# A change to a kernel

A Trainium2 kernel in raw Bass. Each change is traced through the code before it is run; then its result is given, and at the end why.

## The inputs

From the reference program:

~~~python
kernel_name = 'mk_decoder_postln_d1_seqx_r4_9efbc7'
~~~

The reference program's inputs, by name, type and shape:

~~~text
x: float32 [16, 128, 512]
ctx_2048: float32 [16, 128, 512]
mask_BxS2_bk0: bool [16, 128]
L0_attn_W_dbc: float32 [160, 512]
L0_attn_b_dbc: float32 [160]
L0_attn_W_dt: float32 [512, 128]
L0_attn_b_dt: float32 [512]
L0_attn_A_log: float32 [512, 16]
L0_attn_D: float32 [512]
L0_ffn_factors: float32 [8, 512, 512]
L0_ffn_bias: float32 [512]
~~~

## The kernel

This version passes the check below. Parts that the changes do not touch are left out, as marked.

~~~python
from contextlib import ExitStack
# ... lines 2 to 7 stand in the diff
AX_X = mybir.AxisListType.X
P = 128
NT = 16
D = 512
C = D // P
S = 16
R = 128
RANK = 8
G = 4
NG = NT // G
W = G * P
Q = 4
U = Q * C
IT = S // Q
# ... lines 22 to 28 stand in the diff
FSCALE = float(RANK) ** -0.5
def at_least(eng, sem, value):
    if isinstance(value, int) and value <= 0:
        return
# ... lines 33 to 39 stand in the diff
            return stack.enter_context(nc.sbuf_tensor(name, list(shape), dt))
        def ps(name, *shape):
            return stack.enter_context(nc.psum_tensor(name, list(shape), F32))
# ... lines 43 to 58 stand in the diff
        best_sb = sb("best_sb", P, NT)
        valid_sb = sb("valid_sb", P, NT)
        F_sb = sb("F_sb", P, C, D)
        fac_sb = sb("fac_sb", P, RANK, D)
        x_in = sb("x_in", P, D)
        xT_in = sb("xT_in", P, C, P)
        xd_sb = sb("xd_sb", P, G, C, P)
        lo_sb = sb("lo_sb", P, P)
        bc_sb = sb("bc_sb", P, 2 * S)
        ct_sb = sb("ct_sb", S, P)
        sp_sb = sb("sp_sb", P, D)
        delta_t = sb("delta_t", P, C, P)
        delta_sb = sb("delta_sb", P, 2, C, G, P)
        dx_sb = sb("dx_sb", P, 2, G, D)
        B_sb = sb("B_sb", P, NG, S, G)
        C_sb = sb("C_sb", P, Q, W)
        prod_sb = sb("prod_sb", P, Q, G, D)
        a_sb = sb("a_sb", P, RA, G, P)
        h_sb = sb("h_sb", P, RH, W)
        z1_sb = sb("z1_sb", P, G, D)
        x1_sb = sb("x1_sb", P, D)
        x1T_sb = sb("x1T_sb", P, C, P)
        ctx_in = sb("ctx_in", P, D)
        ctxT_in = sb("ctxT_in", P, C, P)
# ... lines 83 to 85 left out
        pT_sb = sb("pT_sb", P, P)
        x2_sb = sb("x2_sb", P, D)
        x2T_sb = sb("x2T_sb", P, C, P)
        o_sb = sb("o_sb", P, D)
# ... lines 90 to 100 left out
        y_ps = ps("y_ps", P, G, D)
        pj_ps = ps("pj_ps", P, D)
        at_ps = ps("at_ps", P, D)
        weights_in, consts_in, alog_in, x_loaded, xT_loaded = map(
            sem, ("weights_in", "consts_in", "alog_in", "x_loaded", "xT_loaded"))
# ... lines 106 to 114 stand in the diff
        abs_done, spexp_done, spln_done, delta_ready, dT_ready, dx_ready, xd_ready = map(
            sem, ("abs_done", "spexp_done", "spln_done", "delta_ready", "dT_ready", "dx_ready", "xd_ready"))
        prod_ready, a_ready, bx_ready, h_ready, hc_ready, y_added = map(
            sem, ("prod_ready", "a_ready", "bx_ready", "h_ready", "hc_ready", "y_added"))
        skip_added, z1_by_dve, z1_by_act = map(sem, ("skip_added", "z1_by_dve", "z1_by_act"))
        st_done = [sem(f"st{n}_done") for n in range(3)]
        mv_done = [sem(f"mv{n}_done") for n in range(3)]
        ve_done = [sem(f"ve{n}_done") for n in range(3)]
        rstd_done = [sem(f"rstd{n}_done") for n in range(3)]
        x1_ready, x1T_ready, x1T_copied, scores_ready, masked, max_done, nmx_ready, p_ready = map(
            sem, ("x1_ready", "x1T_ready", "x1T_copied", "scores_ready", "masked", "max_done", "nmx_ready",
                  "p_ready"))
        rs_done, rv_done, pn_ready, pT_ready, pT_copied, z2_ready, nmr_ready, x2_ready = map(
# ... lines 128 to 134 stand in the diff
                eng.sem_inc(waits_carried, 1)
        block = stack.enter_context(nc.Block())
        def run_iterations(eng, iteration):
            for g in range(NG):
# ... lines 139 to 141 left out
                last = IT - 1 if g == NG - 1 else IT
                with eng.Fori(len(peeled), last) as j:
                    iteration(g, j)
                if g == NG - 1:
                    iteration(g, IT - 1)
# ... lines 147 to 158 stand in the diff
        def _(sp):
            sp.dma_start(WdbcT_sb[:, :, :], WdbcT.rearrange("(c p) n -> p c n", p=P)).then_inc(weights_in, 16)
            sp.dma_start(WdtT_sb[:, :], WdtT).then_inc(weights_in, 16)
            def load_tile(t):
                at_least_alone(sp, lo_ready, t)
                at_least_alone(sp, xd_ready, t)
                sp.dma_start(xT_in[:, :, :], xT[one(t), :, :, :].rearrange("a p c n -> p (a c) n")
                             ).then_inc(xT_loaded, 16)
                at_least_alone(sp, dx_ready, t)
                sp.dma_start(x_in[:, :], x[one(t), :, :].rearrange("a p d -> p (a d)")).then_inc(x_loaded, 16)
            def store_projection(g, tile, t):
                at_least_alone(sp, ct_copied, t + 1)
                sp.dma_start(cT[g, :, one(tile), :].rearrange("s a n -> s (a n)"), ct_sb[:, :]
                             ).then_inc(ct_stored, 16)
            def store_delta(g, tile, t):
                at_least_alone(sp, delta_ready, t + 1)
                at_least_alone(sp, a_ready, GU * (g - 1))
                sp.dma_start(delta_sb[:, g % 2, :, one(tile), :].rearrange("p c a n -> p c (a n)"),
                             delta_t[:, :, :]).then_inc(delta_stored, 16)
            def load_C(i, q, stored):
                at_least_alone(sp, ct_stored, 16 * stored)
                at_least_alone(sp, hc_ready, U * (i - 1) + C * (q + 1))
# ... lines 181 to 189 stand in the diff
            store_projection(0, 0, 0)
            store_delta(0, 0, 0)
            with sp.Fori(1, G) as t:
# ... lines 193 to 197 left out
            def iteration(g, j):
                i = IT * g + j
                if has_projection(g):
                    load_tile(i + G)
                if g == 0:
                    at_least_alone(sp, fsum_ready, j)
# ... lines 204 to 219 stand in the diff
                if more:
                    load_C(i + 1, 0, i + G + 1 if has_projection(g) else NT)
                if has_projection(g):
# ... lines 223 to 226 left out
            def store_out(t):
                at_least_alone(sp, o_ready, t + 1)
                sp.dma_start(out[one(t), :, :].rearrange("a p d -> p (a d)"), o_sb[:, :]).then_inc(out_stored, 16)
            run_iterations(sp, iteration)
            def tail_tile(t, first=False):
                at_least_alone(sp, scores_ready, t)
                sp.dma_start(ctxT_in[:, :, :], ctxT[one(t), :, :, :].rearrange("a p c n -> p (a c) n")
                             ).then_inc(ctxT_loaded, 16)
                at_least_alone(sp, z2_ready, t)
                sp.dma_start(ctx_in[:, :], ctx[one(t), :, :].rearrange("a p d -> p (a d)")
                             ).then_inc(ctx_loaded, 16)
                store_out(t - 1)
            tail_tile(NT - G - 1)
            with sp.Fori(NT - G, NT) as t:
                tail_tile(t)
            store_out(NT - 1)
            sp.wait_ge(out_stored, 16 * NT)
        @block.gpsimd
        def _(pool):
            nc.gpsimd.memset(ones_sb[:, :], 1.0).then_inc(ones_ready, 1)
            nc.gpsimd.memset(mhalf_sb[:, :], -0.5).then_inc(mhalf_ready, 1)
            pool.wait_ge(mhalf_ready, 1)
            pool.wait_ge(D1_ready, 1)
            def store_B(g, tile, t):
                at_least(pool, bc_copied, t + 1)
                nc.gpsimd.tensor_copy(B_sb[:, g, :, one(tile)].rearrange("p s a -> p (s a)"), bc_sb[:, 0:S]
                                      ).then_inc(b_stored, 1)
            def scale_x(g, tile, t):
                at_least(pool, xT_loaded, 16 * (t + 1))
                at_least(pool, skip_added, g)
                nc.gpsimd.tensor_tensor(xd_sb[:, one(tile), :, :].rearrange("p a c n -> p (a c) n"), xT_in[:, :, :],
                                        D1_sb[:, :].rearrange("p (c a) -> p c a", a=1).to_broadcast((P, C, P)),
                                        ALU.mult).then_inc(xd_ready, 1)
            def rstd(n, t):
                at_least(pool, ve_done[n], t + 1)
                nc.gpsimd.tensor_tensor(rstd_sb[:, n:n + 1], ve_sb[:, n:n + 1], mhalf_sb[:, :], ALU.pow
                                        ).then_inc(rstd_done[n], 1)
# ... lines 264 to 267 left out
                store_B(0, t, t)
            def iteration(g, j):
                i = IT * g + j
# ... lines 271 to 282 stand in the diff
                    h = h_sb[:, u % RH, :]
                    nc.gpsimd.tensor_tensor(h, h, C_sb[:, u // C, :], ALU.mult).then_inc(hc_ready, 1)
                    if has_projection(g) and u == 2:
# ... lines 286 to 288 left out
                if g == 0:
                    at_least(pool, fsum_copied, j + 1)
                    diag = F_sb[:, :, :].rearrange("p c d -> p (c d)")
                    diag = diag[:, bass.ds(j * (D + P), P)] if not isinstance(j, int) else diag[:, j * (D + P):j * (D + P) + P]
# ... lines 293 to 305 stand in the diff
            act.wait_ge(consts_in, 16 * N_CONSTS)
            nc.scalar.activation(A_sb[:, :, :], A_sb[:, :, :], ACT.Exp).then_inc(A_exp, 1)
            def copy_lo(t):
                at_least(act, lo_ready, t + 1)
                nc.scalar.activation(lo_sb[:, :], pj_ps[:, 0:R], ACT.Identity, bias=blo_sb[:, :])
                at_least(act, b_stored, t)
                nc.scalar.activation(bc_sb[:, :], pj_ps[:, R:R + 2 * S], ACT.Copy).then_inc(bc_copied, 1)
            def sp_abs(t):
                at_least(act, z_ready, t + 1)
                nc.scalar.activation(sp_sb[:, :], pj_ps[:, :], ACT.Abs).then_inc(abs_done, 1)
# ... lines 316 to 318 left out
            def sp_ln(t):
                at_least(act, spexp_done, t + 1)
                nc.scalar.activation(sp_sb[:, :], sp_sb[:, :], ACT.Ln, bias=1.0).then_inc(spln_done, 1)
# ... lines 322 to 329 left out
            def product(half, n, q, b, slot_count):
# ... lines 331 to 333 left out
                scale = scale[:, n * G + b:n * G + b + 1] if isinstance(n, int) else scale[:, bass.ds(n * G + b, 1)]
                src = dx_sb[:, half, b, :] if isinstance(half, int) else dx_sb[:, one(half), b, :].rearrange("p a d -> p (a d)")
                nc.scalar.activation(prod_sb[:, q, b, :], src, ACT.Copy, scale=scale).then_inc(prod_ready, 1)
            def x1T_copy(t):
                at_least(act, x1T_ready, t + 1)
                nc.scalar.activation(x1T_sb[:, :, :].rearrange("p c n -> p (c n)"), at_ps[:, :], ACT.Copy
                                     ).then_inc(x1T_copied, 1)
            def probs(t):
                at_least(act, nmx_ready, t + 1)
                nc.scalar.activation(p_sb[:, :], sc_sb[:, :], ACT.Exp, bias=nmx_sb[:, :], accum_out=sum_sb[:, :]
                                     ).then_inc(p_ready, 1)
            def pT_copy(t):
                at_least(act, pT_ready, t + 1)
                nc.scalar.activation(pT_sb[:, :], at_ps[:, 0:P], ACT.Copy).then_inc(pT_copied, 1)
            def x2_norm(t):
                at_least(act, nmr_ready, t + 1)
                nc.scalar.activation(x2_sb[:, :], at_ps[:, :], ACT.Identity, bias=nmr_sb[:, :],
                                     scale=rstd_sb[:, 1:2]).then_inc(x2_ready, 1)
            def x2T_copy(t):
                at_least(act, x2T_ready, t + 1)
                nc.scalar.activation(x2T_sb[:, :, :].rearrange("p c n -> p (c n)"), at_ps[:, :], ACT.Copy
                                     ).then_inc(x2T_copied, 1)
            def z1_copy(g, b):
                at_least(act, y_added, GU * (g + 1))
                at_least(act, x1_ready, G * g)
                nc.scalar.activation(z1_sb[:, b, :], y_ps[:, b, :], ACT.Copy).then_inc(z1_by_act, 1)
            act.wait_ge(dx_ready, G)
            act.wait_ge(b_stored, G)
            for b in range(G):
                product(0, 0, 0, b, 0)
            act.wait_ge(A_ready, 1)
            act.wait_ge(zeroed, 1)
            def iteration(g, j):
                i = IT * g + j
                tile = attention_tile(g, j)
                last = g == NG - 1 and isinstance(j, int) and j == IT - 1
                if isinstance(j, int) and j == 0:
                    act.wait_ge(delta_stored, 16 * G * (g + 1))
                for u in range(U):
# ... lines 373 to 376 left out
                    A_col = A_sb[:, c, s:s + 1] if isinstance(s, int) else A_sb[:, c, one(s)]
                    nc.scalar.activation(a_sb[:, u % RA, :, 1:], delta_sb[:, g % 2, c, :, 1:], ACT.Exp, scale=A_col
                                         ).then_inc(a_ready, 1)
                    if q < Q - 1:
# ... lines 381 to 416 stand in the diff
            def tail_tile(t):
                x1T_copy(t)
                probs(t)
# ... lines 420 to 428 stand in the diff
        def _(pe):
# ... lines 430 to 468 stand in the diff
                project(t)
            def x1_transpose(t):
                at_least(pe, x1_ready, t + 1)
                at_least(pe, o_ready, t)
                for c in range(C):
                    last = transpose(at_ps[:, c * P:(c + 1) * P], x1_sb[:, c * P:(c + 1) * P])
                last.then_inc(x1T_ready, 1)
            def scores(t):
                at_least(pe, x1T_copied, t + 1)
                at_least(pe, ctxT_loaded, 16 * (t + 1))
                for c in range(C):
                    last = nc.tensor.matmul(at_ps[:, 0:P], x1T_sb[:, c, :], ctxT_in[:, c, :], start=c == 0,
                                            stop=c == C - 1)
                last.then_inc(scores_ready, 1)
# ... lines 483 to 495 stand in the diff
                    last = transpose(at_ps[:, c * P:(c + 1) * P], x2_sb[:, c * P:(c + 1) * P])
# ... lines 497 to 504 stand in the diff
            def unit_bx(g, j, u):
                i = IT * g + j
# ... lines 507 to 510 left out
                for b in range(G):
                    last = transpose(bx_ps[:, u % 2, b * P:(b + 1) * P], prod_sb[:, q, b, c * P:(c + 1) * P])
                last.then_inc(bx_ready, 1)
            def unit_y(k, u):
                at_least(pe, hc_ready, k + 1)
                c = u % C
                for b in range(G):
                    last = transpose(y_ps[:, b, c * P:(c + 1) * P], h_sb[:, u % RH, b * P:(b + 1) * P], start=False)
                last.then_inc(y_added, 1)
            def skip(g):
                at_least(pe, z1_by_dve, 2 * g)
                at_least(pe, z1_by_act, 2 * g)
                at_least(pe, xd_ready, G * (g + 1))
                for b in range(G):
                    for c in range(C):
                        last = transpose(y_ps[:, b, c * P:(c + 1) * P], xd_sb[:, b, c, :], start=c == 0)
                last.then_inc(skip_added, 1)
            def iteration(g, j):
                i = IT * g + j
                tile = attention_tile(g, j)
                for u in range(U):
                    unit_bx(g, j, u)
                    k = U * i + u - LAG
                    if isinstance(j, int) and j == 0 and u == LAG:
                        skip(g)
# ... lines 536 to 548 stand in the diff
                        if r == 0:
                            at_least(pe, fac_loaded, 16 * (j + 1))
                            at_least(pe, fsum_copied, j)
                        last = nc.tensor.matmul(at_ps[:, :], ident_sb[:, :], fac_sb[:, r, :], start=r == 0,
# ... lines 553 to 574 stand in the diff
            def tail_tile(t):
# ... lines 576 to 581 stand in the diff
                    ffn(t, c)
            tail_tile(NT - G - 1)
            with pe.Fori(NT - G, NT) as t:
# ... lines 585 to 593 stand in the diff
                                    ).then_inc(neg_ready, 1)
            dve.wait_ge(neg_ready, 1)
            nc.vector.reduce_max(best_sb[:, :], neg_sb[:, :].rearrange("p (b n) -> p b n", n=P), AX_X
                                 ).then_inc(best_ready, 1)
            dve.wait_ge(best_ready, 1)
            nc.vector.tensor_scalar(valid_sb[:, :], best_sb[:, :], 0.0, None, ALU.is_ge).then_inc(valid_ready, 1)
            dve.wait_ge(valid_ready, 1)
            def copy_ct(t):
                at_least(dve, ct_ready, t + 1)
                at_least(dve, ct_stored, 16 * t)
                nc.vector.tensor_copy(ct_sb[:, :], pj_ps[0:S, 0:P]).then_inc(ct_copied, 1)
            def softplus_end(t):
                at_least(dve, spln_done, t + 1)
                at_least(dve, delta_stored, 16 * t)
                nc.vector.scalar_tensor_tensor(delta_t[:, :, :].rearrange("p c n -> p (c n)"), pj_ps[:, :], 0.0,
                                               sp_sb[:, :], ALU.max, ALU.add).then_inc(delta_ready, 1)
            def delta_x(g, tile, t):
                at_least(dve, dT_ready, t + 1)
                at_least(dve, x_loaded, 16 * (t + 1))
                at_least(dve, prod_ready, G * S * (g - 1))
                nc.vector.tensor_tensor(dx_sb[:, g % 2, one(tile), :].rearrange("p a d -> p (a d)"), pj_ps[:, :],
                                        x_in[:, :], ALU.mult).then_inc(dx_ready, 1)
# ... lines 616 to 622 left out
            def stats(n, src, t):
                nc.vector.bn_stats(st_sb[:, n, :], src).then_inc(st_done[n], 1)
                at_least_alone(dve, st_done[n], t + 1)
                nc.vector.bn_aggr(mv_sb[:, n, :], st_sb[:, n, :]).then_inc(mv_done[n], 1)
                at_least(dve, mv_done[n], t + 1)
# ... lines 628 to 635 stand in the diff
                nc.vector.tensor_scalar(x1_sb[:, :], z1_sb[:, one(place), :].rearrange("p a d -> p (a d)"),
                                        mv_sb[:, 0, 0:1], rstd_sb[:, 0:1], ALU.subtract, ALU.mult
                                        ).then_inc(x1_ready, 1)
            def mask_and_max(t):
                at_least(dve, scores_ready, t + 1)
                neg = neg_sb[:, t * P:(t + 1) * P] if isinstance(t, int) else neg_sb[:, bass.ds(t * P, P)]
                nc.vector.scalar_tensor_tensor(sc_sb[:, :], at_ps[:, 0:P], SCALE, neg, ALU.mult, ALU.add
                                               ).then_inc(masked, 1)
                at_least(dve, masked, t + 1)
                nc.vector.reduce_max(mx_sb[:, :], sc_sb[:, :], AX_X).then_inc(max_done, 1)
                at_least(dve, max_done, t + 1)
                nc.vector.tensor_scalar(nmx_sb[:, :], mx_sb[:, :], -1.0, None, ALU.mult).then_inc(nmx_ready, 1)
            def normalise_probs(t):
                at_least(dve, p_ready, t + 1)
                nc.vector.reciprocal(rs_sb[:, :], sum_sb[:, :]).then_inc(rs_done, 1)
                at_least(dve, rs_done, t + 1)
                nc.vector.tensor_tensor(rv_sb[:, :], rs_sb[:, :], valid_sb[:, one(t)], ALU.mult).then_inc(rv_done, 1)
                at_least(dve, rv_done, t + 1)
                nc.vector.tensor_scalar(pn_sb[:, :], p_sb[:, :], rv_sb[:, :], None, ALU.mult).then_inc(pn_ready, 1)
            def z2_stats(t):
                at_least(dve, z2_ready, t + 1)
                stats(1, at_ps[:, :], t)
            def z2_shift(t):
                at_least(dve, rstd_done[1], t + 1)
                nc.vector.scalar_tensor_tensor(nmr_sb[:, :], mv_sb[:, 1, 0:1], -1.0, rstd_sb[:, 1:2], ALU.mult,
                                               ALU.mult).then_inc(nmr_ready, 1)
            def z3_stats(t):
                at_least(dve, z3_ready, t + 1)
                stats(2, at_ps[:, :], t)
            def z3_norm(t):
                at_least(dve, rstd_done[2], t + 1)
                at_least(dve, out_stored, 16 * t)
                nc.vector.tensor_scalar(o_sb[:, :], at_ps[:, :], mv_sb[:, 2, 0:1], rstd_sb[:, 2:3], ALU.subtract,
                                        ALU.mult).then_inc(o_ready, 1)
            def z1_copy(g, b):
                at_least(dve, y_added, GU * (g + 1))
                at_least(dve, x1_ready, G * g)
                nc.vector.tensor_copy(z1_sb[:, b, :], y_ps[:, b, :]).then_inc(z1_by_dve, 1)
            def iteration(g, j):
                i = IT * g + j
                tile = attention_tile(g, j)
                for u in range(U):
                    k = U * i + u
                    at_least(dve, a_ready, k + 1)
                    at_least(dve, bx_ready, k + 1)
                    at_least(dve, y_added, k - RH + 1)
# ... lines 682 to 718 stand in the diff
                z2_shift(t)
# ... lines 720 to 732 stand in the diff
    import concourse.bacc as bacc
    from concourse import mybir as mb
    from concourse.bass_utils import run_bass_kernel_spmd
    def channels_first(v):
        v = np.asarray(v).transpose(0, 2, 1).reshape(NT, C, P, P)
        return np.ascontiguousarray(v.transpose(0, 2, 1, 3))
    b_dbc = np.asarray(L0_attn_b_dbc)
    arrays = {
        "x": np.asarray(x),
        "xT": channels_first(x),
        "ctx": np.asarray(ctx_2048),
        "ctxT": channels_first(ctx_2048),
# ... lines 745 to 757 stand in the diff
    nc = bacc.Bacc("TRN2", target_bir_lowering=False, num_devices=1)
    args = {n: nc.dram_tensor(f"in_{n}", v.shape, mb.dt.from_np(v.dtype), kind="ExternalInput").ap()
            for n, v in arrays.items()}
    cT = nc.dram_tensor("c_spread", (NG, S, G, P), F32, kind="Internal").ap()
    out = nc.dram_tensor("out", (NT, P, D), F32, kind="ExternalOutput").ap()
    decoder_layer(nc, cT=cT, out=out, **args)
    r = run_bass_kernel_spmd(nc, [{f"in_{n}": v for n, v in arrays.items()}], core_ids=[0])
    return r.results[0]["out"]
~~~

## The check

Each version is built for the chip and then run in the instruction-level simulator with its race detector on. The run must end, and the outputs must be finite and agree with the reference within bounds. A version can fail by a data race, a semaphore race, a deadlock, NaN or inf, wrong values, a read of memory that it has not written, or a refusal by the build. The simulator fills memory that was never written with NaN and refuses most reads of bytes that still belong to an earlier tile.

## Change 1, to the kernel above

~~~diff
--- before.py
+++ after.py
@@ -2,6 +2,7 @@
 import concourse.bass as bass
 from concourse import mybir
 F32 = mybir.dt.float32
+BF16 = mybir.dt.bfloat16
 U8 = mybir.dt.uint8
 ACT = mybir.ActivationFunctionType
 ALU = mybir.AluOpType
@@ -22,7 +23,11 @@
 GU = S * C
 RA = 8
 RH = 8
-LAG = 4
+LAG = 5
+PARTS = 3
+KB = 32 * PARTS
+NB = D + 2 * S + P
+LEAD = 3
 EPS = 1e-5
 BIG = 1e30
 SCALE = float(D) ** -0.5
@@ -33,7 +38,7 @@
     eng.wait_ge(sem, value)
 def one(i):
     return bass.ds(i, 1)
-def decoder_layer(nc, x, xT, ctx, ctxT, mask, WdbcT, b_lo, b_bc, WdtT, b_dt, A_log, Dv, factors, bias, ident, sel4,
+def decoder_layer(nc, x, xT, ctx, ctxT, mask, WdbcT, b_lo, row_biases, WdtT, b_dt, A_log, Dv, factors, ident, sel4,
                   cT, out):
     with ExitStack() as stack:
         def sb(name, *shape, dt=F32):
@@ -43,16 +48,18 @@
         def sem(name):
             return stack.enter_context(nc.semaphore(name))
         ident_sb = sb("ident_sb", P, P)
-        sel_sb = sb("sel_sb", C, D)
+        sel_raw = sb("sel_raw", KB, D)
+        sel_sb = sb("sel_sb", KB, D, dt=BF16)
         WdbcT_sb = sb("WdbcT_sb", P, C, R + 2 * S)
         WdtT_sb = sb("WdtT_sb", P, D)
         blo_sb = sb("blo_sb", P, 1)
-        bbc_sb = sb("bbc_sb", 1, 2 * S)
-        bdt_sb = sb("bdt_sb", C, P)
         A_sb = sb("A_sb", P, C, S)
         D1_sb = sb("D1_sb", P, C)
-        bias_sb = sb("bias_sb", 1, D)
-        ones_sb = sb("ones_sb", 1, P)
+        raw_sb = sb("raw_sb", KB, NB)
+        rest_sb = sb("rest_sb", KB, NB)
+        part_sb = sb("part_sb", KB, NB, dt=BF16)
+        biases_sb = sb("biases_sb", KB, NB, dt=BF16)
+        ones_sb = sb("ones_sb", KB, P, dt=BF16)
         mhalf_sb = sb("mhalf_sb", P, 1)
         mask_sb = sb("mask_sb", P, NT * P, dt=U8)
         neg_sb = sb("neg_sb", P, NT * P)
@@ -106,9 +113,10 @@
         ctx_loaded, ctxT_loaded, fac_loaded = map(sem, ("ctx_loaded", "ctxT_loaded", "fac_loaded"))
         C_loaded = [sem(f"C{q}_loaded") for q in range(Q)]
         ct_stored, delta_stored, out_stored = map(sem, ("ct_stored", "delta_stored", "out_stored"))
-        zeroed, A_exp, A_ready, D1_ready, neg_ready, best_ready, valid_ready, ones_ready, mhalf_ready = map(
+        zeroed, A_exp, A_ready, D1_ready, neg_ready, best_ready, valid_ready, ones_ready, mhalf_ready, raw_zeroed, sel_ready = map(
             sem, ("zeroed", "A_exp", "A_ready", "D1_ready", "neg_ready", "best_ready", "valid_ready", "ones_ready",
-                  "mhalf_ready"))
+                  "mhalf_ready", "raw_zeroed", "sel_ready"))
+        biases_in, bias_step, biases_ready = map(sem, ("biases_in", "bias_step", "biases_ready"))
         fsum_ready, fsum_copied, F_ready = map(sem, ("fsum_ready", "fsum_copied", "F_ready"))
         lo_ready, bc_copied, b_stored, ct_ready, ct_copied, z_ready = map(
             sem, ("lo_ready", "bc_copied", "b_stored", "ct_ready", "ct_copied", "z_ready"))
@@ -128,7 +136,7 @@
             sem, ("rs_done", "rv_done", "pn_ready", "pT_ready", "pT_copied", "z2_ready", "nmr_ready", "x2_ready"))
         x2T_ready, x2T_copied, z3_ready, o_ready = map(sem, ("x2T_ready", "x2T_copied", "z3_ready", "o_ready"))
         waits_carried = sem("waits_carried")
-        N_WEIGHTS, N_CONSTS = 2, 9
+        N_WEIGHTS, N_CONSTS, N_BIASES = 2, 5, 3 * PARTS
         def at_least_alone(eng, sem, value):
             at_least(eng, sem, value)
             if not isinstance(value, int):
@@ -147,12 +155,11 @@
         def has_projection(g):
             return g < NG - 1
         def attention_tile(g, j):
-            i = IT * g + j
             if g == 0 or (g == 1 and isinstance(j, int) and j == 0):
                 return None
-            if isinstance(j, int) and j == 0:
-                return i - 5, G - 1
-            return i - 5, j - 1
+            return IT * g + j - G - 1
+        def prepares_x1(g):
+            return g > 0
         def finishes_tile(g, j):
             return attention_tile(g, j) is not None and not (g == 1 and isinstance(j, int) and j == 1)
         @block.sync
@@ -181,9 +188,12 @@
                 flat = cT.rearrange("g s b n -> (g s) (b n)")
                 sp.dma_start(C_sb[:, q, :], flat[one(Q * i + q), :].to_broadcast((P, W))).then_inc(C_loaded[q], 16)
             load_tile(0)
-            for dst, src in ((blo_sb[:, :], b_lo), (bbc_sb[:, :], b_bc), (bdt_sb[:, :], b_dt), (sel_sb[:, :], sel4),
-                             (D1_sb[:, :], Dv), (bias_sb[:, :], bias),
-                             (ident_sb[:, :], ident),
+            sp.wait_ge(raw_zeroed, 2)
+            for row in range(0, KB, 32):
+                for dst, src in ((raw_sb[row:row + 1, 0:D + 2 * S], row_biases), (raw_sb[row:row + C, D + 2 * S:NB], b_dt),
+                                 (sel_raw[row:row + C, :], sel4)):
+                    sp.dma_start(dst, src).then_inc(biases_in, 16)
+            for dst, src in ((blo_sb[:, :], b_lo), (D1_sb[:, :], Dv), (ident_sb[:, :], ident),
                              (A_sb[:, :, :], A_log.rearrange("(c p) s -> p c s", p=P)),
                              (mask_sb[:, :], mask.to_broadcast((P, NT * P)))):
                 sp.dma_start(dst, src).then_inc(consts_in, 16)
@@ -204,16 +214,16 @@
                     rows = factors[:, bass.ds(j * P, P), :] if not isinstance(j, int) else factors[:, j * P:(j + 1) * P, :]
                     sp.dma_start(fac_sb[:, :, :], rows.rearrange("r p e -> p r e")).then_inc(fac_loaded, 16)
                 tile = attention_tile(g, j)
-                if tile:
-                    at_least_alone(sp, scores_ready, tile[0])
-                    sp.dma_start(ctxT_in[:, :, :], ctxT[one(tile[0]), :, :, :].rearrange("a p c n -> p (a c) n")
+                if tile is not None:
+                    at_least_alone(sp, scores_ready, tile)
+                    sp.dma_start(ctxT_in[:, :, :], ctxT[one(tile), :, :, :].rearrange("a p c n -> p (a c) n")
                                  ).then_inc(ctxT_loaded, 16)
-                    at_least_alone(sp, z2_ready, tile[0])
-                    sp.dma_start(ctx_in[:, :], ctx[one(tile[0]), :, :].rearrange("a p d -> p (a d)")
+                    at_least_alone(sp, z2_ready, tile)
+                    sp.dma_start(ctx_in[:, :], ctx[one(tile), :, :].rearrange("a p d -> p (a d)")
                                  ).then_inc(ctx_loaded, 16)
                 load_C(i, Q - 1, 0)
-                if tile and finishes_tile(g, j):
-                    store_out(tile[0] - 1)
+                if tile is not None and finishes_tile(g, j):
+                    store_out(tile - 1)
                 if has_projection(g):
                     store_projection(g + 1, j, i + G)
                 more = not (g == NG - 1 and isinstance(j, int) and j == IT - 1)
@@ -271,12 +281,12 @@
                 tile = attention_tile(g, j)
                 for u in range(U):
                     k = U * i + u
-                    if tile and u == 1:
-                        rstd(0, tile[0])
-                    if tile and u == 9:
-                        rstd(1, tile[0])
-                    if tile and finishes_tile(g, j) and u == 0:
-                        rstd(2, tile[0] - 1)
+                    if tile is not None and finishes_tile(g, j) and u == 0:
+                        rstd(2, tile - 1)
+                    if tile is not None and u == 8:
+                        rstd(1, tile)
+                    if prepares_x1(g) and u == 13:
+                        rstd(0, i - G)
                     if u % C == 0:
                         at_least(pool, C_loaded[u // C], 16 * (i + 1))
                     at_least(pool, h_ready, k + 1)
@@ -293,13 +303,11 @@
                     nc.gpsimd.tensor_tensor(diag, diag, ident_sb[:, :], ALU.add).then_inc(F_ready, 1)
             run_iterations(pool, iteration)
             rstd(2, NT - G - 2)
-            def tail_tile(t):
-                rstd(0, t)
-                rstd(1, t)
-                rstd(2, t)
-            tail_tile(NT - G - 1)
+            rstd(1, NT - G - 1)
+            rstd(2, NT - G - 1)
             with pool.Fori(NT - G, NT) as t:
-                tail_tile(t)
+                for n in range(3):
+                    rstd(n, t)
         @block.scalar
         def _(act):
             nc.scalar.preload_act_table_set("natural_log_exp_and_others")
@@ -381,36 +389,36 @@
                         product(g % 2, Q * i + q + 1, q + 1, c, U * (i - 1) + C * (q + 2))
                     elif not last:
                         if c == 0 and has_projection(g):
-                            at_least(act, dx_ready, i + G + 1)
-                            at_least(act, b_stored, i + G + 1)
+                            at_least(act, dx_ready, (i + 1) // IT * IT + G)
+                            at_least(act, b_stored, (i + 1) // IT * IT + G)
                         half = ((i + 1) // IT) % 2 if isinstance(j, int) else (
                             (g % 2) if not has_projection(g) else (j + 1 + IT * g) // IT % 2)
                         product(half, Q * (i + 1), 0, c, U * i + C)
                     if has_projection(g):
-                        if u == 2:
+                        if u == LEAD + 1:
                             copy_lo(i + G)
-                        if u == 5:
+                        if u == LEAD + 5:
                             sp_abs(i + G)
-                        if u == 6:
+                        if u == LEAD + 6:
                             sp_exp(i + G)
-                        if u == 7:
+                        if u == LEAD + 7:
                             sp_ln(i + G)
-                    if g == 0 and u == 12:
+                    if g == 0 and u == LEAD + 9:
                         at_least(act, fsum_ready, j + 1)
                         nc.scalar.activation(F_sb[:, one(j), :].rearrange("p a d -> p (a d)"), at_ps[:, :], ACT.Copy,
                                              scale=FSCALE).then_inc(fsum_copied, 1)
-                    if tile:
-                        if u == 3:
-                            x1T_copy(tile[0])
-                        if u == 5:
-                            probs(tile[0])
-                        if u == 8:
-                            pT_copy(tile[0])
-                        if u == 10:
-                            x2_norm(tile[0])
-                        if u == 11:
-                            x2T_copy(tile[0])
-                    if g > 0 and isinstance(j, int) and j == 0 and u == LAG:
+                    if tile is not None:
+                        if u == LEAD:
+                            x1T_copy(tile)
+                        if u == LEAD + 3:
+                            probs(tile)
+                        if u == LEAD + 6:
+                            pT_copy(tile)
+                        if u == LEAD + 9:
+                            x2_norm(tile)
+                        if u == LEAD + 11:
+                            x2T_copy(tile)
+                    if g > 0 and isinstance(j, int) and j == 0 and u == LAG + 2:
                         z1_copy(g - 1, 2)
                         z1_copy(g - 1, 3)
             run_iterations(act, iteration)
@@ -420,9 +428,9 @@
                 pT_copy(t)
                 x2_norm(t)
                 x2T_copy(t)
-            tail_tile(NT - G - 1)
             z1_copy(NG - 1, 2)
             z1_copy(NG - 1, 3)
+            tail_tile(NT - G - 1)
             with act.Fori(NT - G, NT) as t:
                 tail_tile(t)
         @block.tensor
@@ -430,39 +438,47 @@
             pe.wait_ge(weights_in, 16 * N_WEIGHTS)
             pe.wait_ge(consts_in, 16 * N_CONSTS)
             pe.wait_ge(ones_ready, 1)
+            pe.wait_ge(biases_ready, PARTS)
+            pe.wait_ge(sel_ready, 1)
             def transpose(dst, src, start=True):
                 return nc.tensor.matmul(dst, src, ident_sb[:, :], start=start, stop=True, is_transpose=True,
                                         skip_group_check=True)
-            def proj_lo(t):
+            def proj_bc(t):
                 at_least(pe, xT_loaded, 16 * (t + 1))
                 at_least(pe, dx_ready, t)
+                nc.tensor.matmul(pj_ps[:, R:R + 2 * S], ones_sb[:, :], biases_sb[:, D:D + 2 * S], start=True,
+                                 stop=False)
                 for c in range(C):
-                    nc.tensor.matmul(pj_ps[:, 0:R], WdbcT_sb[:, c, 0:R], xT_in[:, c, :], start=c == 0, stop=c == C - 1)
-                nc.tensor.matmul(pj_ps[:, R:R + 2 * S], ones_sb[:, :], bbc_sb[:, :], start=True, stop=False)
+                    nc.tensor.matmul(pj_ps[:, R:R + 2 * S], xT_in[:, c, :], WdbcT_sb[:, c, R:R + 2 * S], start=False,
+                                     stop=c == C - 1)
+            def proj_lo(t):
                 for c in range(C):
-                    last = nc.tensor.matmul(pj_ps[:, R:R + 2 * S], xT_in[:, c, :], WdbcT_sb[:, c, R:R + 2 * S],
-                                            start=False, stop=c == C - 1)
+                    last = nc.tensor.matmul(pj_ps[:, 0:R], WdbcT_sb[:, c, 0:R], xT_in[:, c, :], start=c == 0,
+                                            stop=c == C - 1)
                 last.then_inc(lo_ready, 1)
             def proj_ct(t):
                 at_least(pe, bc_copied, t + 1)
                 transpose(pj_ps[0:S, 0:P], bc_sb[:, S:2 * S]).then_inc(ct_ready, 1)
-            def proj_z(t):
-                at_least(pe, ct_copied, t + 1)
-                nc.tensor.matmul(pj_ps[:, :], bdt_sb[:, :], sel_sb[:, :], start=True, stop=False,
-                                 skip_group_check=True)
-                for c in range(C):
+            def proj_z(t, chunks):
+                if 0 in chunks:
+                    at_least(pe, ct_copied, t + 1)
+                    nc.tensor.matmul(pj_ps[:, :], biases_sb[:, D + 2 * S:NB], sel_sb[:, :], start=True, stop=False,
+                                     skip_group_check=True)
+                for c in chunks:
                     last = nc.tensor.matmul(pj_ps[:, c * P:(c + 1) * P], WdtT_sb[:, c * P:(c + 1) * P], lo_sb[:, :],
                                             start=False, stop=c == C - 1, skip_group_check=True)
-                last.then_inc(z_ready, 1)
+                if C - 1 in chunks:
+                    last.then_inc(z_ready, 1)
             def proj_dT(t):
                 at_least(pe, delta_ready, t + 1)
                 for c in range(C):
                     last = transpose(pj_ps[:, c * P:(c + 1) * P], delta_t[:, c, :])
                 last.then_inc(dT_ready, 1)
             def project(t):
+                proj_bc(t)
                 proj_lo(t)
                 proj_ct(t)
-                proj_z(t)
+                proj_z(t, range(C))
                 proj_dT(t)
             project(0)
             with pe.Fori(1, G) as t:
@@ -483,13 +499,14 @@
             def p_transpose(t):
                 at_least(pe, pn_ready, t + 1)
                 transpose(at_ps[:, 0:P], pn_sb[:, :]).then_inc(pT_ready, 1)
+            def residual(t):
+                at_least(pe, pT_copied, t + 1)
+                for c in range(C):
+                    transpose(at_ps[:, c * P:(c + 1) * P], x1T_sb[:, c, :], start=c == 0)
             def readout(t):
-                at_least(pe, pT_copied, t + 1)
                 at_least(pe, ctx_loaded, 16 * (t + 1))
-                nc.tensor.matmul(at_ps[:, :], pT_sb[:, :], ctx_in[:, :], start=True, stop=False, skip_group_check=True)
-                for c in range(C):
-                    last = transpose(at_ps[:, c * P:(c + 1) * P], x1T_sb[:, c, :], start=False)
-                last.then_inc(z2_ready, 1)
+                nc.tensor.matmul(at_ps[:, :], pT_sb[:, :], ctx_in[:, :], start=False, stop=True, skip_group_check=True
+                                 ).then_inc(z2_ready, 1)
             def x2_transpose(t):
                 at_least(pe, x2_ready, t + 1)
                 for c in range(C):
@@ -497,8 +514,9 @@
                 last.then_inc(x2T_ready, 1)
             def ffn(t, c):
                 if c == 0:
+                    pe.wait_ge(F_ready, C)
                     at_least(pe, x2T_copied, t + 1)
-                    nc.tensor.matmul(at_ps[:, :], ones_sb[:, :], bias_sb[:, :], start=True, stop=False)
+                    nc.tensor.matmul(at_ps[:, :], ones_sb[:, :], biases_sb[:, 0:D], start=True, stop=False)
                 last = nc.tensor.matmul(at_ps[:, :], x2T_sb[:, c, :], F_sb[:, c, :], start=False, stop=c == C - 1)
                 if c == C - 1:
                     last.then_inc(z3_ready, 1)
@@ -536,13 +554,17 @@
                     if not (isinstance(k, int) and k < 0):
                         unit_y(k, (u - LAG) % U)
                     if has_projection(g):
+                        if u == 0:
+                            proj_bc(i + G)
                         if u == 1:
                             proj_lo(i + G)
-                        if u == 3:
+                        if u == 2:
                             proj_ct(i + G)
+                        if u == 4:
+                            proj_z(i + G, range(C // 2))
                         if u == 5:
-                            proj_z(i + G)
-                        if u == 9:
+                            proj_z(i + G, range(C // 2, C))
+                        if u == 8:
                             proj_dT(i + G)
                     if g == 0 and 2 <= u < 2 + RANK:
                         r = u - 2
@@ -553,22 +575,21 @@
                                                 stop=r == RANK - 1)
                         if r == RANK - 1:
                             last.then_inc(fsum_ready, 1)
-                    if tile:
-                        t = tile[0]
-                        if u == 0 and isinstance(j, int) and (g, j) == (1, 1):
-                            pe.wait_ge(F_ready, C)
-                        if u == 3:
-                            x1_transpose(t)
-                        if u == 4:
-                            scores(t)
+                    if tile is not None:
+                        if u == 0:
+                            x1_transpose(tile)
+                        if u == 2:
+                            scores(tile)
+                        if u == 5:
+                            p_transpose(tile)
+                        if u == 6:
+                            residual(tile)
                         if u == 7:
-                            p_transpose(t)
-                        if u == 8:
-                            readout(t)
-                        if u == 11:
-                            x2_transpose(t)
+                            readout(tile)
+                        if u == 10:
+                            x2_transpose(tile)
                         if u >= 12:
-                            ffn(t, u - 12)
+                            ffn(tile, u - 12)
             run_iterations(pe, iteration)
             for u in range(U - LAG, U):
                 unit_y(GU * NG - U + u, u)
@@ -576,6 +597,7 @@
                 x1_transpose(t)
                 scores(t)
                 p_transpose(t)
+                residual(t)
                 readout(t)
                 x2_transpose(t)
                 for c in range(C):
@@ -585,9 +607,23 @@
                 tail_tile(t)
         @block.vector
         def _(dve):
+            nc.vector.memset(raw_sb[:, :], 0.0).then_inc(raw_zeroed, 1)
+            nc.vector.memset(sel_raw[:, :], 0.0).then_inc(raw_zeroed, 1)
             nc.vector.memset(a_sb[:, :, :, :], 0.0).then_inc(zeroed, 1)
             dve.wait_ge(consts_in, 16 * N_CONSTS)
             nc.vector.tensor_scalar(D1_sb[:, :], D1_sb[:, :], 1.0, None, ALU.add).then_inc(D1_ready, 1)
+            dve.wait_ge(raw_zeroed, 2)
+            dve.wait_ge(biases_in, 16 * N_BIASES)
+            nc.vector.tensor_copy(sel_sb[:, :], sel_raw[:, :]).then_inc(sel_ready, 1)
+            for part in range(PARTS):
+                rest = raw_sb if part == 0 else rest_sb
+                nc.vector.tensor_copy(part_sb[:, :], rest[:, :]).then_inc(bias_step, 1)
+                dve.wait_ge(bias_step, 2 * part + 1)
+                rows = slice(32 * part, 32 * part + 32)
+                nc.vector.tensor_copy(biases_sb[rows, :], part_sb[rows, :]).then_inc(biases_ready, 1)
+                nc.vector.tensor_tensor(rest_sb[:, :], rest[:, :], part_sb[:, :], ALU.subtract).then_inc(bias_step, 1)
+                dve.wait_ge(bias_step, 2 * part + 2)
+                dve.wait_ge(biases_ready, part + 1)
             dve.wait_ge(A_exp, 1)
             nc.vector.tensor_scalar(A_sb[:, :, :], A_sb[:, :, :], -1.0, None, ALU.mult).then_inc(A_ready, 1)
             nc.vector.tensor_scalar(neg_sb[:, :], mask_sb[:, :], BIG, BIG, ALU.mult, ALU.subtract
@@ -628,8 +664,6 @@
                 nc.vector.tensor_scalar(ve_sb[:, n:n + 1], mv_sb[:, n, 1:2], EPS, None, ALU.add
                                         ).then_inc(ve_done[n], 1)
             def z1_stats(t, place):
-                if isinstance(place, int):
-                    at_least(dve, z1_by_act, 2 * (t // G + 1) if isinstance(t, int) else 2)
                 stats(0, z1_sb[:, one(place), :].rearrange("p a d -> p (a d)"), t)
             def x1_norm(t, place):
                 at_least(dve, rstd_done[0], t + 1)
@@ -682,37 +716,38 @@
                     nc.vector.tensor_tensor_scan(h_sb[:, u % RH, :], a_sb[:, u % RA, :, :].rearrange("p b n -> p (b n)"),
                                                  bx_ps[:, u % 2, :], 0.0, ALU.mult, ALU.add).then_inc(h_ready, 1)
                     if has_projection(g):
-                        if u == 3:
+                        if u == 2:
                             copy_ct(i + G)
                         if u == 7:
                             softplus_end(i + G)
-                        if u == 9:
+                        if u == 8:
                             delta_x(g + 1, j, i + G)
-                    if tile:
-                        t, place = tile
-                        if u == 0:
-                            if finishes_tile(g, j):
-                                z3_norm(t - 1)
-                            z1_stats(t, place)
-                        if u == 1:
-                            x1_norm(t, place)
-                        if u == 4:
-                            mask_and_max(t)
-                        if u == 5:
-                            normalise_probs(t)
+                    if tile is not None:
+                        if u == 0 and finishes_tile(g, j):
+                            z3_norm(tile - 1)
+                        if u == 2:
+                            mask_and_max(tile)
+                        if u == 3:
+                            normalise_probs(tile)
+                        if u == 7:
+                            z2_stats(tile)
                         if u == 8:
-                            z2_stats(t)
-                        if u == 9:
-                            z2_shift(t)
+                            z2_shift(tile)
                         if u == 15:
-                            z3_stats(t)
+                            z3_stats(tile)
+                    if prepares_x1(g):
+                        if u == 12:
+                            if isinstance(j, int) and j == 0:
+                                dve.wait_ge(z1_by_act, 2 * g)
+                                dve.wait_ge(z1_by_dve, 2 * g)
+                            z1_stats(i - G, j)
+                        if u == 13:
+                            x1_norm(i - G, j)
                     if g > 0 and isinstance(j, int) and j == 0 and u == LAG - 1:
                         z1_copy(g - 1, 0)
                         z1_copy(g - 1, 1)
             run_iterations(dve, iteration)
-            def tail_tile(t, place):
-                z1_stats(t, place)
-                x1_norm(t, place)
+            def tail_tile(t):
                 mask_and_max(t)
                 normalise_probs(t)
                 z2_stats(t)
@@ -720,13 +755,15 @@
                 z3_stats(t)
                 z3_norm(t)
             z3_norm(NT - G - 2)
-            tail_tile(NT - G - 1, G - 1)
             z1_copy(NG - 1, 0)
             z1_copy(NG - 1, 1)
+            tail_tile(NT - G - 1)
             dve.wait_ge(z1_by_act, 2 * NG)
             dve.wait_ge(z1_by_dve, 2 * NG)
             with dve.Fori(NT - G, NT) as t:
-                tail_tile(t, t - (NT - G))
+                z1_stats(t, t - (NT - G))
+                x1_norm(t, t - (NT - G))
+                tail_tile(t)
 def kernel(x, ctx_2048, mask_BxS2_bk0, L0_attn_W_dbc, L0_attn_b_dbc, L0_attn_W_dt, L0_attn_b_dt, L0_attn_A_log,
            L0_attn_D, L0_ffn_factors, L0_ffn_bias):
     import numpy as np
@@ -745,13 +782,12 @@
         "mask": np.asarray(mask_BxS2_bk0).reshape(1, NT * P),
         "WdbcT": np.ascontiguousarray(np.asarray(L0_attn_W_dbc).T),
         "b_lo": np.ascontiguousarray(b_dbc[:R].reshape(P, 1)),
-        "b_bc": np.ascontiguousarray(b_dbc[R:].reshape(1, 2 * S)),
+        "row_biases": np.concatenate([np.asarray(L0_ffn_bias), b_dbc[R:]]).reshape(1, D + 2 * S),
         "WdtT": np.ascontiguousarray(np.asarray(L0_attn_W_dt).T),
         "b_dt": np.asarray(L0_attn_b_dt).reshape(C, P),
         "A_log": np.asarray(L0_attn_A_log),
         "Dv": np.ascontiguousarray(np.asarray(L0_attn_D).reshape(C, P).T),
         "factors": np.asarray(L0_ffn_factors),
-        "bias": np.asarray(L0_ffn_bias).reshape(1, D),
         "ident": np.eye(P, dtype=np.float32),
         "sel4": np.repeat(np.eye(C, dtype=np.float32), P, axis=1),
     }
~~~

### Trace

1. The hunks in order:
   - BF16, LAG 4→5, PARTS=3, KB=96, NB=512+32+128=672, LEAD=3.
   - The signature takes `row_biases` for `b_bc` and `bias`.
   - New buffers are `sel_raw`, `raw_sb`, `rest_sb`, `part_sb`, `biases_sb`, bf16 `sel_sb` and `ones_sb`. New semaphores are `raw_zeroed`, `sel_ready`, `biases_in`, `bias_step`, `biases_ready`.
   - N_CONSTS is 5 and N_BIASES is 9.
   - `attention_tile` becomes i-5 as a plain number, and `prepares_x1` is added.
   - SP gets nine bias DMAs.
   - Pool `rstd` places move; the tails change.
   - ACT places move, the `dx_ready`/`b_stored` bounds change, and the tail z1 copies come first.
   - PE: `proj_bc` is split off, `proj_z` is halved, `residual` precedes `readout`, and the F_ready wait moves into `ffn`.
   - DVE: bias splitting is added, and x1 is prepared one iteration early.
   - Host arrays change to match.

2. Space. Visible new buffers: 2688·2 + 1344·2 + 2048 + 1024 + 256 = 11392 bytes per partition. The old ones were 2048+128+512+2048+512 = 5248, so growth is 6144. The printed buffers total about 201000 bytes, counting roughly 1.5 KiB for the hidden small ones. The Trainium skill (SBUF) gives about 208 KiB usable, 212992 bytes. This fits by more than 5 KiB.

3. Bias setup. DVE memsets `raw_sb` and `sel_raw`, each incrementing `raw_zeroed`. SP waits for 2, then writes rows 0, 32, 64 (plus C rows for b_dt and sel4): 3 rows × 3 DMAs = 9, and DVE waits 144. The consts are blo, D1, ident, A, mask = 5. SP waits on DVE memsets that have no wait before them, so no cycle exists. D1_ready needs only consts, which SP issues without waiting on DVE again.

4. Splitting. For part 0, `part_sb` is copied from raw, bias_step=1 is awaited, rows 0:32 are copied, `rest_sb` = raw - part, then bias_step=2 and biases_ready=1 are awaited. Part 1 reads `rest_sb`, waits 3, copies rows 32:64, waits 4 and 2. Part 2 waits 5, then 6 and 3. Every same-engine read has its wait, including the overwrite of `part_sb`. All 96 rows of `biases_sb` are written; PE waits for 3. Starts 0, 32, 64 are legal quadrants, and the two-input subtract starts both at partition 0.

5. Values. Ones [96,128] against biases [96,512] sum rows 0, 32, 64, the three bf16 parts; other rows are zero in those columns. For b_dt, row 32p+c meets sel row 32p+c. sel is 0/1 and exact. Three parts recover about 24 bits. `ones_sb` is fully memset and `ones_ready` awaited. Operands are both bf16, and the output is fp32 PSUM.

6. `pj_ps` is one bank. Does `proj_lo` with start=True damage bc? `first_mm` clears bits, not data, and the bc group has already ended. `lo_ready` sits on a later matmul; MATMULs complete in program order, so `copy_lo` sees both. In `proj_z`, the start is at u=4 and chunks 2,3 at u=5; no `pj_ps` write lies between, so bits stay. Closed by `skip_group_check=True` and the printed order.

7. `at_ps`: `residual` transposes with start at c=0 only. c=0 clears the bank and sets columns 0:128; c=1..3 find clear bits, overwrite and set. The PSUM page says an fp32 transpose sets the bit. `readout` with start=False then adds over 512 columns. `residual` waits `pT_copied`, so ACT's read of at_ps[:,0:P] is over.

8. Is the moved F_ready wait also what guarded `at_ps` at (1,1)? x1_transpose(0) waits x1_ready 1. That comes from DVE at (1,0) u=13, after `z1_by_act` ≥ 2, which ACT increments at (1,0) u=7, after its fsum copy at (0,3) u=12 on a strict FIFO. The overwrite is ordered. `ffn` itself waits F_ready=C before reading F.

9. x1 early. At i, DVE writes `x1_sb` for tile i-4 at u=13, while PE transposed tile i-5 at u=0. DVE has waited scores_ready for i-5 at u=2, which follows that transpose. At (1,0): tile 0, place 0, both z1 waits are 2. At (2,0): tile 4, waits 4. At (3,3): tile 11. z1_copy(1) at (2,0) needs x1_ready 4, given by tiles 0..3. Tail z1 copies need 12, given by 0..11.

10. Group turnover, g=1, j=0, i=4. PE u=4 does unit_y(63), giving y_added=64=GU. DVE copies banks 0,1 at u=4, ACT banks 2,3 at u=7. PE u=5 `skip` waits both. ACT up to u=7 needs h_ready for earlier slots only, lo_ready from PE u=1 and y_added from PE u=4. DVE reaching u=4 needs bx 4, issued before unit_y. At (2,0), DVE u=3 additionally waits `p_ready` from ACT u=6, which needs nmx from DVE u=2. No cycle. DVE k-RH+1 at u=7 asks 64, so LAG=5 leaves room.

11. Middle iteration crossings:
   - PE u=2 and Pool u=2 wait `bc_copied` from ACT u=4, whose lo_ready came at PE u=1.
   - PE u=6 waits pT_copied from ACT u=9, which waits pT_ready from PE u=5; sp_abs at ACT 8 waits z_ready from PE 5.
   - DVE u=7 waits spln from ACT u=10; a(10) needs only scans 0..2.
   - DVE u=8 waits Pool u=8, which needs scan 7 and ve from DVE u=7.
   - PE u=10 waits x2_ready from ACT u=12; a(12) needs scans 0..4, nmr comes from DVE u=8.
   - PE u=12 waits ACT u=14; a(14) needs scans 0..6, and x2T comes from PE u=10.
   - DVE u=13 waits rstd(0) from Pool u=13, placed before Pool waits for h of 13.
   All close on these places. The exact `a` slot wait is left out; this rests on RA=8, unchanged.

12. The bounds: i=3 gives 4//4·4+4=8, tiles 4..7, produced at DVE u=8, awaited at ACT u=12. i=1 gives 4: group 0 is complete. The product reads only that group's dx half and B rows, so the weaker wait covers its operands. Did anything else lean on the stronger one? `sp_sb`, `bc_sb` and `lo_sb` rewrites are held by z_ready, b_stored and lo_ready.

13. `tile` may now be 0 at (1,1); every printed test is `is not None`, and finishes_tile is false there. rstd(2) at (1,2) takes tile 0, whose z3_stats ran at (1,1) u=15. At (3,3) the tile is 10.

14. Tails. Pool: rstd(2,10), rstd(1,11), rstd(2,11), then 0,1,2 for 12..15. DVE: z3_norm(10), z1 copies, tile 11, then x1 and tail for 12..15. ACT: z1 copies then tile 11. PE: unit_y for u=11..15 gives y_added 256 before x1_transpose(11), whose x1_ready 12 is already met. Counts agree on every engine.

15. No fault was found. The riskiest access is `readout` adding onto transposed data, closed by `start=c == 0` in `residual` and the fp32 transpose bit rule. Next is the early `x1_sb` write, closed by the scores_ready wait at u=2. Residual doubt lies in hidden waits and builder treatment of mixed bf16/fp32 groups. The forecast is a pass.

Verdict before the run: it passes the check (chance of passing: 83 in 100).

### Result

The version passed the check.

## Why change 1 passed

A near version deadlocked:

~~~text
DeadlockException: Deadlock detected!
simulate(): machine quiescent with 44 timeline(s) still parked — deadlock:
  core 0 I-127: parked on SemWait { wait: SyncWait { sync_type: semaphore, id: 141, ant_name: Some("delta_ready"), wait_mode: sem_ge_imm, wait_value: Some(5), wait_reg: None }, receive_overhead_ns: 0 }
  core 0 I-1525: parked on SemWait { wait: SyncWait { sync_type: semaphore, id: 143, ant_name: Some("dx_ready"), wait_mode: sem_ge_imm, wait_value: Some(5), wait_reg: None }, receive_overhead_ns: 4 }
[cut]
~~~

From that version to this one (the hunks that bear on the fault; 5 others are left out):

~~~diff
--- before.py
+++ after.py
@@ -390,17 +390,17 @@
                     elif not last:
                         if c == 0 and has_projection(g):
-                            at_least(act, dx_ready, i + G + 1)
-                            at_least(act, b_stored, i + G + 1)
+                            at_least(act, dx_ready, (i + 1) // IT * IT + G)
+                            at_least(act, b_stored, (i + 1) // IT * IT + G)
                         half = ((i + 1) // IT) % 2 if isinstance(j, int) else (
                             (g % 2) if not has_projection(g) else (j + 1 + IT * g) // IT % 2)
                         product(half, Q * (i + 1), 0, c, U * i + C)
                     if has_projection(g):
-                        if u == LEAD + 3:
+                        if u == LEAD + 1:
                             copy_lo(i + G)
+                        if u == LEAD + 5:
+                            sp_abs(i + G)
+                        if u == LEAD + 6:
+                            sp_exp(i + G)
                         if u == LEAD + 7:
-                            sp_abs(i + G)
-                        if u == LEAD + 8:
-                            sp_exp(i + G)
-                        if u == LEAD + 9:
                             sp_ln(i + G)
                     if g == 0 and u == LEAD + 9:
~~~

The fragile place is ACT at u=12. There the wait on `dx_ready` stands before `product` for the next iteration, and any softplus call placed at the same u comes only after it in the loop body.

In the near version `sp_ln` sat at `LEAD + 9`, which is also u=12, behind `at_least(act, dx_ready, i + G + 1)`. At i=0 that wait asks for 5. The fifth increment needs `sp_ln(4)`, then `softplus_end` (`delta_ready` 5), `proj_dT` and `delta_x`. ACT therefore waits for its own later instruction. The message fits: one timeline is parked on `delta_ready` 5, likely SP in `store_delta`, and one on `dx_ready` 5, likely ACT.

Two edits in one hunk remove the cycle. `sp_ln` now stands at `LEAD + 7`, u=10, ahead of the wait. The bound `(i + 1) // IT * IT + G` asks only 4 at i=0, which is enough because that product still reads group 0's half. At i=3 the bound is again 8, tile 7 of the current iteration. There only the earlier `sp_ln` protects: ACT u=10, DVE u=7, PE u=8, DVE u=8, then ACT u=12. The bound alone would have moved the deadlock to i=3 (not run).

The deciding rule comes from the code: an engine's wait may not depend on an instruction placed after it in that engine's own stream.

The trace in hindsight. The forecast was right. Steps 11 and 12 decided it: `spln_done` comes from ACT u=10, and `dx_ready` 8 at i=3 is produced at DVE u=8 and awaited at ACT u=12. Neither step says that within u=12 the `product` wait precedes the placed calls, which is what broke the near version.

The growth of 6144 bytes, `y_added` 64 and 256, the tiles 0, 4 and 11, and the bounds 4 and 8 all hold.

Step 2 rests on an estimate for left-out buffers, and step 11 on the hidden slot wait for `a_sb`. The pass settles for the simulator the doubts about hidden waits and about the mixed bf16/fp32 groups; it shows nothing about the chip.

To carry over. When stages are moved between slots of an unrolled multi-engine loop, check inside each slot whether a wait stands before an instruction of the same engine that feeds it. Test a relaxed wait bound at the group's last iteration as well, where it may be as strong as before.
